# A change to a kernel

A Trainium2 kernel in raw Bass. Each change is traced through the code before it is run; then its result is given, and at the end why.

## The inputs

From the reference program:

~~~python
kernel_name = 'mk_adj_resnorm_d2_adj_r2_095f83'
~~~

The reference program's inputs, by name, type and shape:

~~~text
x: float32 [32, 256, 128]
adj: float32 [256, 256]
L0_gnn_W1: float32 [128, 128]
L0_gnn_b1: float32 [128]
L0_gnn_W2: float32 [128, 128]
L0_gnn_b2: float32 [128]
L1_gnn_Wg0: float32 [128, 128]
L1_gnn_bg0: float32 [128]
L1_gnn_Wg1: float32 [128, 128]
L1_gnn_bg1: float32 [128]
L1_gnn_Wih: float32 [4, 512, 128]
L1_gnn_Whh: float32 [4, 512, 128]
L1_gnn_bih: float32 [4, 512]
L1_gnn_bhh: float32 [4, 512]
~~~

## The kernel

This version passes the check below. Parts that the changes do not touch are left out, as marked.

~~~python
from contextlib import ExitStack
import concourse.bass as bass
from concourse import mybir
ALU = mybir.AluOpType
ACT = mybir.ActivationFunctionType
F32 = mybir.dt.float32
AX_X = mybir.AxisListType.X
P = 128
T = 2
N = T * P
LN_EPS = 1e-5
TINY = 1e-30
POINTS = 7
ROUNDS = 9
BIG = 1e38
FLOOR = 1e-37
DEFLATE = 8.0 * 2.0 ** -24
class Chain:
    def __init__(self, engine, sem, base=0):
        self.engine, self.sem, self.base, self.n = engine, sem, base, 0
    def post(self, ins):
        self.n += 1
        ins.then_inc(self.sem, 1)
    def wait(self, n):
        self.engine.wait_ge(self.sem, self.base + n)
    def __call__(self, ins):
        self.n += 1
        ins.then_inc(self.sem, 1)
        self.engine.wait_ge(self.sem, self.base + self.n)
def spectral_lstm_kernel(nc, x, adj, W1, b1, W2, b2, Wg0, bg0, Wg1, bg1, Wih, Whh, bih, bhh, out, DEBUG=None):
    B = x.shape[0]
    with ExitStack() as ctx:
        def sb(name, shape, dt=F32):
            return ctx.enter_context(nc.sbuf_tensor(name, shape, dt))
        def sem(name):
            return ctx.enter_context(nc.semaphore(name))
        banks = [ctx.enter_context(nc.psum_tensor(f"bank{i}", [P, 512], F32)) for i in range(8)]
        GR = 4
        H = P // 2
        adj_sb = sb("adj_sb", [P, T, N])
        adjT = sb("adjT", [P, T, N])
        ident = sb("ident", [P, P])
        ones = sb("ones", [P, P])
        one_col = sb("one_col", [P, 1])
        A = sb("A", [P, T, N + 1])
        I_vec = sb("I_vec", [P, T, N + 1])
        I_ = I_vec[:, :, 0:N]
# ... lines 48 to 52 left out
        QT = sb("QT", [P, T, N])
# ... lines 54 to 56 left out
        U = sb("U", [P, T, N])
        UT = sb("UT", [P, T, N])
        S = sb("S", [P, T, N])
# ... lines 60 to 70 left out
        NB = sb("NB", [P, N])
        junk = sb("junk", [P, T, N])
# ... lines 73 to 79 left out
        qtmp = sb("qtmp", [P, T, N])
# ... lines 81 to 83 left out
        F = GR * POINTS
# ... lines 85 to 107 left out
        Z = sb("Z", [P, T, N])
        ZT = sb("ZT", [P, T, N])
# ... lines 110 to 119 left out
        D = P
        C = B // 8
        CHUNKS = B // C
        CW = C * D
        xs = sb("xs", [P, T, B * D])
        G = sb("G", [P, T, B * D])
        W1s, W2s, Wg0s, Wg1s = (sb(n, [P, P]) for n in ("W1s", "W2s", "Wg0s", "Wg1s"))
        b1_bc = sb("b1_bc", [P, D])
        b2_bc = sb("b2_bc", [P, D])
        bg0_row = sb("bg0_row", [1, C, D])
        bg1_row = sb("bg1_row", [1, D])
        rsum_row = sb("rsum_row", [1, 2, N])
        wstage = [a_[:].rearrange("p n f -> p (n f)")[:, 0:2048] for a_ in (dx, q)]
        WT = [sb("WihT", [P, 16, P]), sb("WhhT", [P, 16, P])]
        bstage = sb("bstage", [16, 2, P])
        bias = sb("bias", [P, 16])
        xst = sb("xst", [P, T, CW])
        xT = sb("xT", [P, T, CW])
        xw = sb("xw", [P, T, CW])
        Ub2 = sb("Ub2", [P, T, D])
        rsumU = sb("rsumU", [P, T])
        rl = sb("rl", [P, T, CW])
        urT = sb("urT", [P, C, N])
        st6 = sb("st6", [P, T * C, 6])
        mvc = sb("mvc", [P, T * C, 2])
        MV = sb("MV", [P, T, B, 2])
        rstd = sb("rstd", [P, T, B])
        rsq = sb("rsq", [P, T, B])
        x1c = xst
        axT = urT
        h1 = rl
        ahT = sb("ahT", [P, C, N])
        hc = sb("hc", [P, C, N])
        dx_flat = dx[:].rearrange("p n f -> p (n f)")
        q_flat = q[:].rearrange("p n f -> p (n f)")
        gates = [a_[:, 0:2048].rearrange("p (g c) -> p g c", g=4) for a_ in (dx_flat, q_flat)]
        cell, prod, tcell = (dx_flat[:, 2048 + 512 * i:2560 + 512 * i] for i in range(3))
        hid = q_flat[:, 2048:2560]
        JOBS = []
        for half in range(2):
            one = hc[:].rearrange("p c n -> p (c n)")[:, half * 512:(half + 1) * 512]
            JOBS.append((1, 0, one, one, (512,)))
        for wd in (2, 3, 4):
            nw = N // wd
            for s_ in range(wd):
                seq = hc[:, :, s_:s_ + (nw - 1) * wd + 1:wd]
                JOBS.append((wd, s_, seq, seq if s_ == wd - 1 else None, (C, nw)))
        NJ = len(JOBS)
        GATES = [3 if s_ == 0 else 4 for _, s_, _, _, _ in JOBS]
        NG = sum(GATES)
        PR = sum(2 for _, s_, _, _, _ in JOBS if s_)
        def shaped(flat, shape):
            n = 1
            for k in shape:
                n *= k
            return flat[:, 0:n] if len(shape) == 1 else flat[:, 0:n].rearrange("p (c w) -> p c w", c=shape[0])
        (x_loaded, w_loaded, gw_loaded, wT_ready, wT_saved, bias_ready, rsum_ready, rsum_saved, xst_ready, xT_ready,
# ... lines 177 to 179 left out
         x2_stats, x2_root, out_ready, y_used, fin_link, prod_ready) = [sem(n) for n in (
# ... lines 181 to 184 left out
             "hT_ready, x2_ready, x2_stats, x2_root, out_ready, y_used, fin_link, prod_ready").split(", ")]
# ... lines 186 to 234 left out
        PHASES = [(k * 64, (k + 1) * 64, k * 64) for k in range(4)]
        HH = (21, 18)
        def hh_before(j, t0):
            return j * HH[0] if t0 == 0 else j * HH[1] + P * (HH[0] - HH[1])
        def qtmp_before(j, t0):
            return j * 2 if t0 == 0 else j + P
        MS_LINKS = 2 * (P - 1) + 14
        CONSTS = 8 + POINTS
        block = ctx.enter_context(nc.Block())
        @block.sync
        def _(sp):
            sp.dma_start(adj_sb[:], adj.rearrange("(t p) n -> p t n", p=P)).then_inc(loaded_adj, 16)
            for dst, src in ((W1s, W1), (W2s, W2), (Wg0s, Wg0), (Wg1s, Wg1)):
                sp.dma_start(dst[:], src).then_inc(w_loaded, 16)
            sp.dma_start(b1_bc[:], b1.partition_broadcast(P)).then_inc(w_loaded, 16)
            sp.dma_start(b2_bc[:], b2.partition_broadcast(P)).then_inc(w_loaded, 16)
            for k in range(C):
                sp.dma_start(bg0_row[:, k, :], bg0.unsqueeze(0)).then_inc(w_loaded, 16)
            sp.dma_start(bg1_row[:], bg1.unsqueeze(0)).then_inc(w_loaded, 16)
            for w_, (src, bsrc) in enumerate(((Wih, bih), (Whh, bhh))):
                sp.dma_start(wstage[w_].rearrange("p (k d) -> p k d", k=16),
                             src.rearrange("w (g r) d -> r (w g) d", r=P)).then_inc(gw_loaded, 16)
                sp.dma_start(bstage[:, w_, :], bsrc.rearrange("w (g r) -> (w g) r", r=P)).then_inc(gw_loaded, 16)
            for t in range(T):
                sp.dma_start(xs[:, t, :].rearrange("p (b d) -> p b d", b=B),
                             x[:, t * P:(t + 1) * P, :].rearrange("b p d -> p b d")).then_inc(x_loaded, 16)
            if not DEBUG:
                with sp.Fori(0, CHUNKS) as c:
                    sp.wait_ge(out_ready, (c + 1) * T * C)
                    for t in range(T):
                        sp.dma_start(out[bass.ds(c * C, C), t * P:(t + 1) * P, :].rearrange("b p d -> p b d"),
                                     xs[:, t, bass.ds(c * CW, CW)].rearrange("p (b d) -> p b d", b=C)
                                     ).then_inc(stored, 16)
                sp.wait_ge(stored, 16 * T * CHUNKS)
            if DEBUG:
                sp.wait_ge(U_saved, 2)
                o = out.rearrange("b n d -> (b n d)").rearrange("(t p c) -> p t c", p=P, t=T)
                things = {"U": U, "UT": UT, "Z": Z, "QT": QT}
                n = 0
                for i, nm in enumerate(("U", "UT", "Z", "QT")):
                    sp.dma_start(o[:, :, i * N:(i + 1) * N], things[nm][:]).then_inc(stored, 16)
                sp.dma_start(o[:, 0, 1024:1280], d_row[:]).then_inc(stored, 16)
                sp.dma_start(o[:, 1, 1024:1280], e_row[:]).then_inc(stored, 16)
                sp.dma_start(o[:, 0, 1280:1282], lo[:]).then_inc(stored, 16)
                sp.wait_ge(stored, 16 * 7)
        @block.gpsimd
        def _(pool):
            link = Chain(pool, pool_link)
            nc.gpsimd.memset(ones[:], 1.0).then_inc(consts, 1)
            nc.gpsimd.memset(one_col[:], 1.0).then_inc(consts, 1)
            nc.gpsimd.memset(eps_col[:], LN_EPS).then_inc(consts, 1)
            for k in range(POINTS):
                nc.gpsimd.memset(frac[:, k:k + 1], (k + 1) / (POINTS + 1)).then_inc(consts, 1)
            for i, ahead in enumerate((A_done, qtmp_ready, G_saved, aggb_ready, y_used, x2_ready)):
                nc.gpsimd.memset(credit[:, i:i + 1], 0.0).then_inc(ahead, 1)
            link(nc.gpsimd.memset(ident[:], 0.0))
            nc.gpsimd.affine_select(out=ident[:], in_=ident[:], compare_op=ALU.not_equal, fill=1.0, base=0,
                                    pattern=[[-1, P]], channel_multiplier=1).then_inc(consts, 1)
            link(nc.gpsimd.memset(I_vec[:], 0.0))
            nc.gpsimd.affine_select(out=I_, in_=I_, compare_op=ALU.not_equal, fill=1.0, base=0,
                                    pattern=[[P, T], [-1, N]], channel_multiplier=1).then_inc(consts, 1)
            link(nc.gpsimd.memset(below[:], 1.0))
            nc.gpsimd.affine_select(out=below[:], in_=below[:], compare_op=ALU.is_gt, fill=0.0, base=0,
                                    pattern=[[P, T], [-1, N + 1]], channel_multiplier=1).then_inc(consts, 1)
            link(nc.gpsimd.memset(lower_half[:], 1.0))
            nc.gpsimd.affine_select(out=lower_half[:], in_=lower_half[:], compare_op=ALU.is_gt, fill=0.0, base=H,
                                    pattern=[[0, 1]], channel_multiplier=-1).then_inc(consts, 1)
            link(nc.gpsimd.memset(swap[:], 0.0))
            link(nc.gpsimd.affine_select(out=swap[:], in_=swap[:], compare_op=ALU.not_equal, fill=1.0, base=-H,
                                         pattern=[[-1, P]], channel_multiplier=1))
            link(nc.gpsimd.affine_select(out=swap[:], in_=swap[:], compare_op=ALU.not_equal, fill=1.0, base=H,
                                         pattern=[[-1, P]], channel_multiplier=1))
            link(nc.gpsimd.tensor_copy(pair[:], swap[:]))
            nc.gpsimd.affine_select(out=pair[:], in_=pair[:], compare_op=ALU.not_equal, fill=1.0, base=0,
                                    pattern=[[-1, P]], channel_multiplier=1).then_inc(consts, 1)
            link(nc.gpsimd.memset(QT[:], 0.0))
            nc.gpsimd.affine_select(out=QT[:], in_=QT[:], compare_op=ALU.not_equal, fill=1.0, base=0,
                                    pattern=[[P, T], [-1, N]], channel_multiplier=1).then_inc(QT_done, 1)
            for j0, j1, c0 in PHASES:
                t0 = c0 // P
                with pool.Fori(j0, j1) as j:
                    for t in range(t0, T):
                        pool.wait_ge(qtmp_ready, 1 + qtmp_before(j, t0) + t - t0 + 1)
                        nc.gpsimd.tensor_tensor(QT[:, t, :], QT[:, t, :], qtmp[:, t, :],
                                                ALU.add).then_inc(QT_done, 1)
        @block.scalar
        def _(act):
# ... lines 322 to 332 left out
            for j0, j1, c0 in PHASES:
                t0 = c0 // P
                with act.Fori(j0, j1) as j:
# ... lines 336 to 341 left out
                    for t in range(t0, T):
                        nc.scalar.activation(qtmp[:, t, :], banks[5][:, 0:N], ACT.Copy,
                                             scale=parts[:, 0, t:t + 1]).then_inc(qtmp_ready, 1)
            act.wait_ge(x_loaded, 16 * T)
            with act.Fori(0, CHUNKS) as c:
                for t in range(T):
                    nc.scalar.activation(xst[:, t, :], xs[:, t, bass.ds(c * CW, CW)], ACT.Copy).then_inc(xst_ready, 1)
                for t in range(T):
                    act.wait_ge(xT_ready, c * T + t + 1)
                    nc.scalar.activation(xT[:, t, :], banks[1 + t][:, :], ACT.Copy).then_inc(xT_saved, 1)
                for t in range(T):
                    act.wait_ge(G_ready, c * T + t + 1)
                    nc.scalar.activation(G[:, t, bass.ds(c * CW, CW)], banks[3 + t][:, :],
                                         ACT.Copy).then_inc(G_saved, 1)
            act.wait_ge(Znorm_ready, 1)
            nc.scalar.activation(zr[:, 0:2], nsq[:], ACT.Sqrt).then_inc(Zroot_ready, 1)
            with act.Fori(0, CHUNKS) as c:
                for t in range(T):
                    act.wait_ge(aggb_ready, 1 + c * T + t + 1)
                    nc.scalar.activation(rl[:, t, :], rl[:, t, :], ACT.Relu).then_inc(relu_ready, 1)
                for t in range(T):
                    act.wait_ge(ur_ready, c * T + t + 1)
                    nc.scalar.activation(urT[:, 2 * t:2 * t + 2, :].rearrange("p c n -> p (c n)"),
                                         banks[2 + t][:, :], ACT.Copy).then_inc(ur_saved, 1)
            act.wait_ge(x1_stats, 1)
            nc.scalar.activation(rsq[:], MV[:, :, :, 1], ACT.Sqrt, bias=eps_col[:, 0:1]).then_inc(x1_root, 1)
            with act.Fori(0, CHUNKS) as c:
                for t in range(T):
                    act.wait_ge(ax_ready, c * T + t + 1)
                    nc.scalar.activation(axT[:, 2 * t:2 * t + 2, :].rearrange("p c n -> p (c n)"),
                                         banks[t][:, :], ACT.Copy).then_inc(ax_saved, 1)
                for t in range(T):
                    act.wait_ge(h1_ready, c * T + t + 1)
                    nc.scalar.activation(h1[:, t, :], banks[2 + t][:, :], ACT.Relu).then_inc(h1_saved, 1)
                for t in range(T):
                    act.wait_ge(ah_ready, c * T + t + 1)
                    nc.scalar.activation(ahT[:, 2 * t:2 * t + 2, :].rearrange("p c n -> p (c n)"),
                                         banks[4 + t][:, :], ACT.Copy).then_inc(ah_saved, 1)
                for t in range(T):
                    act.wait_ge(h2_ready, c * T + t + 1)
                    nc.scalar.activation(hc[:, 2 * t:2 * t + 2, :].rearrange("p c n -> p (c n)"),
                                         banks[6 + t][:, :], ACT.Relu).then_inc(h2_saved, 1)
                for k, (wd, step, _, _, shape) in enumerate(JOBS):
                    act.wait_ge(gates_ready, c * NJ + k + 1)
                    for g_, fn in ((0, ACT.Sigmoid), (2, ACT.Tanh), (1, ACT.Sigmoid), (3, ACT.Sigmoid)):
                        if g_ == 1 and step == 0:
                            continue
                        nc.scalar.activation(shaped(gates[k % 2][:, g_, :], shape),
                                             shaped(banks[4 * (k % 2) + g_][:, :], shape), fn,
                                             bias=bias[:, 4 * (wd - 1) + g_:4 * (wd - 1) + g_ + 1]
                                             ).then_inc(act_done, 1)
                    act.wait_ge(cell_ready, c * NJ + k + 1)
                    nc.scalar.activation(shaped(tcell, shape), shaped(cell, shape),
                                         ACT.Tanh).then_inc(tanh_ready, 1)
            act.wait_ge(x2_stats, 1)
            nc.scalar.activation(rsq[:], MV[:, :, :, 1], ACT.Sqrt, bias=eps_col[:, 0:1]).then_inc(x2_root, 1)
        @block.tensor
        def _(pe):
# ... lines 400 to 421 left out
            def over_rows(out_ap, lhs, rhs, t0):
                for t in range(t0, T):
                    ins = nc.tensor.matmul(out_ap, lhs(t), rhs(t), start=(t == t0), stop=(t == T - 1))
                return ins
# ... lines 426 to 489 left out
            def square(bank, lhsT, rhs):
                for m in range(T):
                    for k in range(T):
                        ins = nc.tensor.matmul(banks[bank][:, m * N:(m + 1) * N], lhsT[:, k, m * P:(m + 1) * P],
                                               rhs[:, k, :], start=(k == 0), stop=(k == T - 1))
                return ins
# ... lines 496 to 503 left out
            with pe.Fori(0, CHUNKS) as c:
# ... lines 505 to 518 left out
                pe.wait_ge(ur_saved, (c + 1) * T)
                pe.wait_ge(y_used, 1 + c * T)
                for t in range(T):
                    for b in range(C):
# ... lines 523 to 525 left out
            hidden = lambda shape: shaped(hid, shape)
            def gate_products(k, which, rhs, start, stop):
                wd, step, _, _, shape = JOBS[k]
                for g_ in (0, 2, 1, 3):
                    if g_ == 1 and step == 0:
                        continue
                    ins = nc.tensor.matmul(shaped(banks[4 * (k % 2) + g_][:, :], shape),
                                           WT[which][:, 4 * (wd - 1) + g_, :], rhs, start=start, stop=stop)
                return ins
            with pe.Fori(0, CHUNKS) as c:
                pe.wait_ge(x1c_ready, (c + 1) * T * C)
                for b in range(C):
                    o = banks[b // 2][:, b % 2 * N:(b % 2 + 1) * N]
                    for k in range(T):
                        ins = nc.tensor.matmul(o, x1c[:, k, b * P:(b + 1) * P], adjT[:, k, :], start=(k == 0),
                                               stop=(k == T - 1))
                    if b % 2:
                        ins.then_inc(ax_ready, 1)
                pe.wait_ge(ax_saved, (c + 1) * T)
                for t in range(T):
                    nc.tensor.matmul(banks[2 + t][:, :], rsum_row[:, 0, t * P:(t + 1) * P],
                                     bg0_row[:].rearrange("o c d -> o (c d)"), start=True, stop=False,
                                     skip_group_check=True)
                    for b in range(C):
                        ins = nc.tensor.matmul(banks[2 + t][:, b * P:(b + 1) * P], axT[:, b, t * P:(t + 1) * P],
                                               Wg0s[:], start=False, stop=(b == C - 1), skip_group_check=True)
                    ins.then_inc(h1_ready, 1)
                pe.wait_ge(h1_saved, (c + 1) * T)
                pe.wait_ge(x2_ready, 1 + c * T)
                for b in range(C):
                    o = banks[4 + b // 2][:, b % 2 * N:(b % 2 + 1) * N]
                    for k in range(T):
                        ins = nc.tensor.matmul(o, h1[:, k, b * P:(b + 1) * P], adjT[:, k, :], start=(k == 0),
                                               stop=(k == T - 1))
                    if b % 2:
                        ins.then_inc(ah_ready, 1)
                pe.wait_ge(ah_saved, (c + 1) * T)
                for t in range(T):
                    nc.tensor.matmul(banks[6 + t][:, :], bg1_row[:], rsum_row[:].rearrange("o c n -> o (c n)"),
                                     start=True, stop=False)
                    nc.tensor.matmul(banks[6 + t][:, :], Wg1s[:],
                                     ahT[:, 2 * t:2 * t + 2, :].rearrange("p c n -> p (c n)"),
                                     start=False, stop=True).then_inc(h2_ready, 1)
                pe.wait_ge(h2_saved, (c + 1) * T)
                for k, (wd, step, seq, dst, shape) in enumerate(JOBS):
                    if k >= 2 and step == 0:
                        pe.wait_ge(hid_ready, c * NJ + k)
                    if k >= 2:
                        pe.wait_ge(act_done, c * NG + sum(GATES[:k - 1]))
                    ins = gate_products(k, 0, seq, True, step == 0)
                    if step > 0:
                        pe.wait_ge(hid_ready, c * NJ + k)
                        ins = gate_products(k, 1, hidden(shape), False, True)
                    ins.then_inc(gates_ready, 1)
                pe.wait_ge(hid_ready, (c + 1) * NJ)
                for t in range(T):
                    for b in range(C):
                        ins = nc.tensor.transpose(banks[4 + t][:, b * P:(b + 1) * P], hc[:, b, t * P:(t + 1) * P],
                                                  ident[:])
                    ins.then_inc(hT_ready, 1)
        @block.vector
        def _(dve):
            V = nc.vector
# ... lines 589 to 591 left out
            for t in range(T):
                dve.wait_ge(adjT_ready, t + 1)
                V.tensor_copy(adjT[:, t, :], banks[t][:, 0:N]).then_inc(adjT_saved, 1)
            dve.wait_ge(adjT_saved, T)
            link(V.tensor_tensor(S[:], adj_sb[:], adjT[:], ALU.add))
# ... lines 597 to 731 left out
            def pivots(chain, steps, shifted, pivot, width_):
                for i in range(1, steps):
                    chain(V.reciprocal(inv[:, 0:width_], pivot(i - 1)))
                    chain(V.scalar_tensor_tensor(out=pivot(i), in0=inv[:, 0:width_], scalar=e2d[:, i:i + 1],
                                                 in1=shifted(i), op0=ALU.mult, op1=ALU.add))
# ... lines 737 to 833 left out
            K = N // 16 - 1
# ... lines 835 to 842 left out
            def spread(row):
                return row.unsqueeze(1).to_broadcast([P, T, K])
            def every16(first):
                return slice(first, first + 16 * (K - 1) + 1, 16)
# ... lines 847 to 891 left out
            for i, dst in enumerate((U, UT)):
                dve.wait_ge(Uraw_ready, i + 1)
                V.tensor_copy(dst[:].rearrange("p t n -> p (t n)"), banks[2 + i][:, :]).then_inc(Uraw_saved, 1)
            dve.wait_ge(gram_ready, 1)
            vec(V.tensor_scalar(wk[:], I_, 1.5, None, ALU.mult))
# ... lines 897 to 899 left out
            for i, dst in enumerate((U, UT)):
                dve.wait_ge(U_ready, i + 1)
                V.tensor_copy(dst[:].rearrange("p t n -> p (t n)"), banks[5 + i][:, :]).then_inc(U_saved, 1)
            net = Chain(dve, net_link)
            dve.wait_ge(U_saved, 2)
# ... lines 905 to 909 left out
            def stats(chain, c):
                for t in range(T):
                    for b in range(C):
                        V.bn_stats(st6[:, t * C + b, :], xw[:, t, b * D:(b + 1) * D]).then_inc(chain.sem, 1)
                        chain.n += 1
                dve.wait_ge(chain.sem, chain.base + chain.n)
                for t in range(T):
                    V.tensor_scalar(xs[:, t, bass.ds(c * CW, CW)], xw[:, t, :], 1.0, None,
                                    ALU.mult).then_inc(chain.sem, 1)
                for i in range(T * C):
                    V.bn_aggr(mvc[:, i, :], st6[:, i, :]).then_inc(chain.sem, 1)
                chain.n += T + T * C
                dve.wait_ge(chain.sem, chain.base + chain.n)
                chain(V.tensor_scalar(MV[:, :, bass.ds(c * C, C), :].rearrange("p t c k -> p t (c k)"),
                                      mvc[:].rearrange("p (t c) k -> p t (c k)", t=T), 1.0, None, ALU.mult))
            def over_batches(tile):
                return tile.unsqueeze(1).to_broadcast([P, C, D])
            STATS = 2 * T * C + T + 1
            with dve.Fori(0, CHUNKS) as c:
# ... lines 929 to 934 left out
                for t in range(T):
                    dve.wait_ge(y_ready, c * T + t + 1)
                    here = xs[:, t, bass.ds(c * CW, CW)]
                    V.tensor_tensor(xw[:, t, :], here, banks[4 + t][:, :], ALU.add).then_inc(y_used, 1)
                    dve.wait_ge(y_used, 1 + c * T + t + 1)
                    here = xw[:, t, :].rearrange("p (c d) -> p c d", c=C)
                    net(V.tensor_tensor(here, here, over_batches(Ub2[:, t, :]), ALU.add))
# ... lines 942 to 946 left out
            FIN = T + STATS
            with dve.Fori(0, CHUNKS) as c:
                fin = Chain(dve, fin_link, 1 + c * FIN)
                for t in range(T):
                    for b in range(C):
                        here = xs[:, t, bass.ds(c * CW + b * D, D)]
                        V.tensor_scalar(x1c[:, t, b * D:(b + 1) * D], here, MV[:, t, bass.ds(c * C + b, 1), 0],
                                        rstd[:, t, bass.ds(c * C + b, 1)], ALU.subtract,
                                        ALU.mult).then_inc(x1c_ready, 1)
                dve.wait_ge(x1c_ready, (c + 1) * T * C)
                for t in range(T):
                    fin(V.tensor_scalar(xs[:, t, bass.ds(c * CW, CW)], x1c[:, t, :], 1.0, None, ALU.mult))
                done = 0
                for k, (wd, step, _, dst, shape) in enumerate(JOBS):
                    g_ = [shaped(gates[k % 2][:, i, :], shape) for i in range(4)]
                    cl = shaped(cell, shape)
                    pr = shaped(prod, shape)
                    dve.wait_ge(act_done, c * NG + done + 2)
                    if step == 0:
                        V.tensor_tensor(cl, g_[0], g_[2], ALU.mult).then_inc(cell_ready, 1)
                    else:
                        V.tensor_tensor(pr, g_[0], g_[2], ALU.mult).then_inc(prod_ready, 1)
                        dve.wait_ge(act_done, c * NG + done + 3)
                        V.tensor_tensor(cl, cl, g_[1], ALU.mult).then_inc(prod_ready, 1)
                        dve.wait_ge(prod_ready, c * PR + sum(2 for i in range(k + 1) if JOBS[i][1]))
                        V.tensor_tensor(cl, cl, pr, ALU.add).then_inc(cell_ready, 1)
                    done += GATES[k]
                    dve.wait_ge(act_done, c * NG + done)
                    dve.wait_ge(tanh_ready, c * NJ + k + 1)
                    V.tensor_tensor(shaped(hid, shape) if dst is None else dst, g_[3],
                                    shaped(tcell, shape), ALU.mult).then_inc(hid_ready, 1)
                for t in range(T):
                    dve.wait_ge(hT_ready, c * T + t + 1)
                    here = xs[:, t, bass.ds(c * CW, CW)]
                    V.tensor_tensor(xw[:, t, :], here, banks[4 + t][:, :], ALU.add).then_inc(x2_ready, 1)
                dve.wait_ge(x2_ready, 1 + (c + 1) * T)
                stats(fin, c)
                assert fin.n == FIN
            V.tensor_copy(sm[:, 0:1], sm[:, 1:2]).then_inc(x2_stats, 1)
            dve.wait_ge(x2_root, 1)
            V.reciprocal(rstd[:], rsq[:]).then_inc(x2_stats, 1)
            dve.wait_ge(x2_stats, 2)
            with dve.Fori(0, CHUNKS) as c:
                for t in range(T):
                    for b in range(C):
                        here = xs[:, t, bass.ds(c * CW + b * D, D)]
                        ins = V.tensor_scalar(here, here, MV[:, t, bass.ds(c * C + b, 1), 0],
                                              rstd[:, t, bass.ds(c * C + b, 1)], ALU.subtract, ALU.mult)
                        ins.then_inc(out_ready, 1)
_INS = ['x', 'adj', 'L0_gnn_W1', 'L0_gnn_b1', 'L0_gnn_W2', 'L0_gnn_b2', 'L1_gnn_Wg0', 'L1_gnn_bg0', 'L1_gnn_Wg1',
        'L1_gnn_bg1', 'L1_gnn_Wih', 'L1_gnn_Whh', 'L1_gnn_bih', 'L1_gnn_bhh']
def kernel(**inputs):
# ... lines 999 to 1004 left out
    for name in _INS:
        a = _np.ascontiguousarray(inputs[name])
        arrays[f"in_{name}_dram"] = a
        args.append(nc.dram_tensor(f"in_{name}_dram", a.shape, _mybir.dt.from_np(a.dtype), kind="ExternalInput").ap())
    args.append(nc.dram_tensor("out_0_dram", inputs['x'].shape, F32, kind="ExternalOutput").ap())
# ... lines 1010 to 1013 left out
~~~

## The check

Each version is built for the chip and then run in the instruction-level simulator with its race detector on. The run must end, and the outputs must be finite and agree with the reference within bounds. A version can fail by a data race, a semaphore race, a deadlock, NaN or inf, wrong values, a read of memory that it has not written, or a refusal by the build. The simulator fills memory that was never written with NaN and refuses most reads of bytes that still belong to an earlier tile.

## Change 1, to the kernel above

~~~diff
--- before.py
+++ after.py
@@ -145,29 +145,45 @@
         MV = sb("MV", [P, T, B, 2])
         rstd = sb("rstd", [P, T, B])
         rsq = sb("rsq", [P, T, B])
-        x1c = xst
-        axT = urT
-        h1 = rl
-        ahT = sb("ahT", [P, C, N])
-        hc = sb("hc", [P, C, N])
+        spare = iter(G[:].rearrange("p t n -> p (t n)")[:, i * T * CW:(i + 1) * T * CW] for i in range(8))
+        def tiles(flat):
+            return flat.rearrange("p (t n) -> p t n", t=T)
+        def sequences(flat):
+            return flat.rearrange("p (c n) -> p c n", c=C)
+        x1c = [xst, tiles(next(spare))]
+        h1 = [rl, tiles(next(spare))]
+        xws = [xw, tiles(next(spare))]
+        axT = [urT, sequences(next(spare))]
+        ahT = [sequences(next(spare)) for _ in range(2)]
+        hc = [sequences(next(spare)) for _ in range(2)]
         dx_flat = dx[:].rearrange("p n f -> p (n f)")
         q_flat = q[:].rearrange("p n f -> p (n f)")
-        gates = [a_[:, 0:2048].rearrange("p (g c) -> p g c", g=4) for a_ in (dx_flat, q_flat)]
-        cell, prod, tcell = (dx_flat[:, 2048 + 512 * i:2560 + 512 * i] for i in range(3))
-        hid = q_flat[:, 2048:2560]
+        gates, cell, prod, tcell = [], [], [], []
+        for flat in (dx_flat, q_flat):
+            gates.append(flat[:, 0:2048].rearrange("p (g c) -> p g c", g=4))
+            for i, buf in enumerate((cell, prod, tcell)):
+                buf.append(flat[:, 2048 + 512 * i:2560 + 512 * i])
+        hid = [m[:].rearrange("p t n -> p (t n)") for m in (junk, qtmp)]
         JOBS = []
         for half in range(2):
-            one = hc[:].rearrange("p c n -> p (c n)")[:, half * 512:(half + 1) * 512]
-            JOBS.append((1, 0, one, one, (512,)))
+            JOBS.append((1, 0, lambda h, half=half: h.rearrange("p c n -> p (c n)")[:, half * 512:(half + 1) * 512],
+                         True, (512,)))
         for wd in (2, 3, 4):
             nw = N // wd
             for s_ in range(wd):
-                seq = hc[:, :, s_:s_ + (nw - 1) * wd + 1:wd]
-                JOBS.append((wd, s_, seq, seq if s_ == wd - 1 else None, (C, nw)))
+                JOBS.append((wd, s_, lambda h, s_=s_, wd=wd, nw=nw: h[:, :, s_:s_ + (nw - 1) * wd + 1:wd],
+                             s_ == wd - 1, (C, nw)))
         NJ = len(JOBS)
         GATES = [3 if s_ == 0 else 4 for _, s_, _, _, _ in JOBS]
         NG = sum(GATES)
-        PR = sum(2 for _, s_, _, _, _ in JOBS if s_)
+        PAIRS = CHUNKS // 2
+        def jobs_before(i, k, s):
+            return i * 2 * NJ + 2 * k + s
+        def acts_before(i, k, s):
+            return i * 2 * NG + 2 * sum(GATES[:k]) + s * GATES[k]
+        def prods_before(i, k, s):
+            later = [2 if step else 0 for _, step, _, _, _ in JOBS]
+            return i * 2 * sum(later) + 2 * sum(later[:k]) + s * later[k]
         def shaped(flat, shape):
             n = 1
             for k in shape:
@@ -177,12 +193,13 @@
          xT_saved, G_ready, G_saved, net_link, Ub2_ready, agg_ready, aggb_ready, relu_ready, ur_ready, ur_saved,
          y_ready, x1_stats, x1_root, x1c_ready, ax_ready, ax_saved, h1_ready, h1_saved, ah_ready, ah_saved,
          h2_ready, h2_saved, gates_ready, act_done, cell_ready, tanh_ready, hid_ready, hT_ready, x2_ready,
-         x2_stats, x2_root, out_ready, y_used, fin_link, prod_ready) = [sem(n) for n in (
+         x2_stats, x2_root, out_ready, y_used, fin_link, prod_ready,
+         x1s_ready) = [sem(n) for n in (
              "x_loaded, w_loaded, gw_loaded, wT_ready, wT_saved, bias_ready, rsum_ready, rsum_saved, xst_ready, "
              "xT_ready, xT_saved, G_ready, G_saved, net_link, Ub2_ready, agg_ready, aggb_ready, relu_ready, "
              "ur_ready, ur_saved, y_ready, x1_stats, x1_root, x1c_ready, ax_ready, ax_saved, h1_ready, h1_saved, "
              "ah_ready, ah_saved, h2_ready, h2_saved, gates_ready, act_done, cell_ready, tanh_ready, hid_ready, "
-             "hT_ready, x2_ready, x2_stats, x2_root, out_ready, y_used, fin_link, prod_ready").split(", ")]
+             "hT_ready, x2_ready, x2_stats, x2_root, out_ready, y_used, fin_link, prod_ready, x1s_ready").split(", ")]
         loaded_adj = sem("loaded_adj")
         consts = sem("consts")
         pool_link = sem("pool_link")
@@ -365,34 +382,47 @@
                                          banks[2 + t][:, :], ACT.Copy).then_inc(ur_saved, 1)
             act.wait_ge(x1_stats, 1)
             nc.scalar.activation(rsq[:], MV[:, :, :, 1], ACT.Sqrt, bias=eps_col[:, 0:1]).then_inc(x1_root, 1)
-            with act.Fori(0, CHUNKS) as c:
-                for t in range(T):
-                    act.wait_ge(ax_ready, c * T + t + 1)
-                    nc.scalar.activation(axT[:, 2 * t:2 * t + 2, :].rearrange("p c n -> p (c n)"),
-                                         banks[t][:, :], ACT.Copy).then_inc(ax_saved, 1)
-                for t in range(T):
-                    act.wait_ge(h1_ready, c * T + t + 1)
-                    nc.scalar.activation(h1[:, t, :], banks[2 + t][:, :], ACT.Relu).then_inc(h1_saved, 1)
-                for t in range(T):
-                    act.wait_ge(ah_ready, c * T + t + 1)
-                    nc.scalar.activation(ahT[:, 2 * t:2 * t + 2, :].rearrange("p c n -> p (c n)"),
-                                         banks[4 + t][:, :], ACT.Copy).then_inc(ah_saved, 1)
-                for t in range(T):
-                    act.wait_ge(h2_ready, c * T + t + 1)
-                    nc.scalar.activation(hc[:, 2 * t:2 * t + 2, :].rearrange("p c n -> p (c n)"),
-                                         banks[6 + t][:, :], ACT.Relu).then_inc(h2_saved, 1)
+            with act.Fori(0, PAIRS) as i:
+                for s in range(2):
+                    if s == 0:
+                        act.wait_ge(x1c_ready, (i + 1) * 2 * T * C)
+                    for t in range(T):
+                        nc.scalar.activation(x1c[s][:, t, :], xs[:, t, bass.ds(i * (2 * CW) + s * CW, CW)],
+                                             ACT.Copy).then_inc(x1s_ready, 1)
+                for s in range(2):
+                    for t in range(T):
+                        act.wait_ge(ax_ready, (i * 2 + s) * T + t + 1)
+                        nc.scalar.activation(axT[s][:, 2 * t:2 * t + 2, :].rearrange("p c n -> p (c n)"),
+                                             banks[4 * s + 2 + t][:, :], ACT.Copy).then_inc(ax_saved, 1)
+                for s in range(2):
+                    for t in range(T):
+                        act.wait_ge(h1_ready, (i * 2 + s) * T + t + 1)
+                        nc.scalar.activation(h1[s][:, t, :], banks[4 * s + t][:, :], ACT.Relu).then_inc(h1_saved, 1)
+                for s in range(2):
+                    for t in range(T):
+                        act.wait_ge(ah_ready, (i * 2 + s) * T + t + 1)
+                        nc.scalar.activation(ahT[s][:, 2 * t:2 * t + 2, :].rearrange("p c n -> p (c n)"),
+                                             banks[4 * s + 2 + t][:, :], ACT.Copy).then_inc(ah_saved, 1)
+                for s in range(2):
+                    for t in range(T):
+                        act.wait_ge(h2_ready, (i * 2 + s) * T + t + 1)
+                        nc.scalar.activation(hc[s][:, 2 * t:2 * t + 2, :].rearrange("p c n -> p (c n)"),
+                                             banks[4 * s + t][:, :], ACT.Relu).then_inc(h2_saved, 1)
                 for k, (wd, step, _, _, shape) in enumerate(JOBS):
-                    act.wait_ge(gates_ready, c * NJ + k + 1)
-                    for g_, fn in ((0, ACT.Sigmoid), (2, ACT.Tanh), (1, ACT.Sigmoid), (3, ACT.Sigmoid)):
-                        if g_ == 1 and step == 0:
-                            continue
-                        nc.scalar.activation(shaped(gates[k % 2][:, g_, :], shape),
-                                             shaped(banks[4 * (k % 2) + g_][:, :], shape), fn,
-                                             bias=bias[:, 4 * (wd - 1) + g_:4 * (wd - 1) + g_ + 1]
-                                             ).then_inc(act_done, 1)
-                    act.wait_ge(cell_ready, c * NJ + k + 1)
-                    nc.scalar.activation(shaped(tcell, shape), shaped(cell, shape),
-                                         ACT.Tanh).then_inc(tanh_ready, 1)
+                    for s in range(2):
+                        act.wait_ge(gates_ready, jobs_before(i, k, s) + 1)
+                        if k == 1:
+                            act.wait_ge(hid_ready, jobs_before(i, 0, s) + 1)
+                        for g_, fn in ((0, ACT.Sigmoid), (2, ACT.Tanh), (1, ACT.Sigmoid), (3, ACT.Sigmoid)):
+                            if g_ == 1 and step == 0:
+                                continue
+                            nc.scalar.activation(shaped(gates[s][:, g_, :], shape),
+                                                 shaped(banks[4 * s + g_][:, :], shape), fn,
+                                                 bias=bias[:, 4 * (wd - 1) + g_:4 * (wd - 1) + g_ + 1]
+                                                 ).then_inc(act_done, 1)
+                        act.wait_ge(cell_ready, jobs_before(i, k, s) + 1)
+                        nc.scalar.activation(shaped(tcell[s], shape), shaped(cell[s], shape),
+                                             ACT.Tanh).then_inc(tanh_ready, 1)
             act.wait_ge(x2_stats, 1)
             nc.scalar.activation(rsq[:], MV[:, :, :, 1], ACT.Sqrt, bias=eps_col[:, 0:1]).then_inc(x2_root, 1)
         @block.tensor
@@ -523,66 +553,69 @@
                         ins = nc.tensor.matmul(banks[4 + t][:, b * P:(b + 1) * P], urT[:, b, t * P:(t + 1) * P],
                                                W2s[:], start=True, stop=True)
                     ins.then_inc(y_ready, 1)
-            hidden = lambda shape: shaped(hid, shape)
-            def gate_products(k, which, rhs, start, stop):
+            def gate_products(k, s, which, rhs, start, stop):
                 wd, step, _, _, shape = JOBS[k]
                 for g_ in (0, 2, 1, 3):
                     if g_ == 1 and step == 0:
                         continue
-                    ins = nc.tensor.matmul(shaped(banks[4 * (k % 2) + g_][:, :], shape),
+                    ins = nc.tensor.matmul(shaped(banks[4 * s + g_][:, :], shape),
                                            WT[which][:, 4 * (wd - 1) + g_, :], rhs, start=start, stop=stop)
                 return ins
-            with pe.Fori(0, CHUNKS) as c:
-                pe.wait_ge(x1c_ready, (c + 1) * T * C)
+            def times_adj(src, s, done):
                 for b in range(C):
-                    o = banks[b // 2][:, b % 2 * N:(b % 2 + 1) * N]
+                    o = banks[4 * s + 2 + b // 2][:, b % 2 * N:(b % 2 + 1) * N]
                     for k in range(T):
-                        ins = nc.tensor.matmul(o, x1c[:, k, b * P:(b + 1) * P], adjT[:, k, :], start=(k == 0),
+                        ins = nc.tensor.matmul(o, src[:, k, b * P:(b + 1) * P], adjT[:, k, :], start=(k == 0),
                                                stop=(k == T - 1))
                     if b % 2:
-                        ins.then_inc(ax_ready, 1)
-                pe.wait_ge(ax_saved, (c + 1) * T)
-                for t in range(T):
-                    nc.tensor.matmul(banks[2 + t][:, :], rsum_row[:, 0, t * P:(t + 1) * P],
-                                     bg0_row[:].rearrange("o c d -> o (c d)"), start=True, stop=False,
-                                     skip_group_check=True)
-                    for b in range(C):
-                        ins = nc.tensor.matmul(banks[2 + t][:, b * P:(b + 1) * P], axT[:, b, t * P:(t + 1) * P],
-                                               Wg0s[:], start=False, stop=(b == C - 1), skip_group_check=True)
-                    ins.then_inc(h1_ready, 1)
-                pe.wait_ge(h1_saved, (c + 1) * T)
-                pe.wait_ge(x2_ready, 1 + c * T)
-                for b in range(C):
-                    o = banks[4 + b // 2][:, b % 2 * N:(b % 2 + 1) * N]
-                    for k in range(T):
-                        ins = nc.tensor.matmul(o, h1[:, k, b * P:(b + 1) * P], adjT[:, k, :], start=(k == 0),
-                                               stop=(k == T - 1))
-                    if b % 2:
-                        ins.then_inc(ah_ready, 1)
-                pe.wait_ge(ah_saved, (c + 1) * T)
-                for t in range(T):
-                    nc.tensor.matmul(banks[6 + t][:, :], bg1_row[:], rsum_row[:].rearrange("o c n -> o (c n)"),
-                                     start=True, stop=False)
-                    nc.tensor.matmul(banks[6 + t][:, :], Wg1s[:],
-                                     ahT[:, 2 * t:2 * t + 2, :].rearrange("p c n -> p (c n)"),
-                                     start=False, stop=True).then_inc(h2_ready, 1)
-                pe.wait_ge(h2_saved, (c + 1) * T)
-                for k, (wd, step, seq, dst, shape) in enumerate(JOBS):
-                    if k >= 2 and step == 0:
-                        pe.wait_ge(hid_ready, c * NJ + k)
-                    if k >= 2:
-                        pe.wait_ge(act_done, c * NG + sum(GATES[:k - 1]))
-                    ins = gate_products(k, 0, seq, True, step == 0)
-                    if step > 0:
-                        pe.wait_ge(hid_ready, c * NJ + k)
-                        ins = gate_products(k, 1, hidden(shape), False, True)
-                    ins.then_inc(gates_ready, 1)
-                pe.wait_ge(hid_ready, (c + 1) * NJ)
-                for t in range(T):
-                    for b in range(C):
-                        ins = nc.tensor.transpose(banks[4 + t][:, b * P:(b + 1) * P], hc[:, b, t * P:(t + 1) * P],
-                                                  ident[:])
-                    ins.then_inc(hT_ready, 1)
+                        ins.then_inc(done, 1)
+            with pe.Fori(0, PAIRS) as i:
+                for s in range(2):
+                    pe.wait_ge(x1s_ready, (i * 2 + s + 1) * T)
+                    times_adj(x1c[s], s, ax_ready)
+                for s in range(2):
+                    pe.wait_ge(ax_saved, (i * 2 + s + 1) * T)
+                    pe.wait_ge(x2_ready, 1 + i * (2 * T))
+                    for t in range(T):
+                        nc.tensor.matmul(banks[4 * s + t][:, :], rsum_row[:, 0, t * P:(t + 1) * P],
+                                         bg0_row[:].rearrange("o c d -> o (c d)"), start=True, stop=False,
+                                         skip_group_check=True)
+                        for b in range(C):
+                            ins = nc.tensor.matmul(banks[4 * s + t][:, b * P:(b + 1) * P],
+                                                   axT[s][:, b, t * P:(t + 1) * P], Wg0s[:], start=False,
+                                                   stop=(b == C - 1), skip_group_check=True)
+                        ins.then_inc(h1_ready, 1)
+                for s in range(2):
+                    pe.wait_ge(h1_saved, (i * 2 + s + 1) * T)
+                    times_adj(h1[s], s, ah_ready)
+                for s in range(2):
+                    pe.wait_ge(ah_saved, (i * 2 + s + 1) * T)
+                    for t in range(T):
+                        nc.tensor.matmul(banks[4 * s + t][:, :], bg1_row[:], rsum_row[:].rearrange("o c n -> o (c n)"),
+                                         start=True, stop=False)
+                        nc.tensor.matmul(banks[4 * s + t][:, :], Wg1s[:],
+                                         ahT[s][:, 2 * t:2 * t + 2, :].rearrange("p c n -> p (c n)"),
+                                         start=False, stop=True).then_inc(h2_ready, 1)
+                for k, (wd, step, seq, _, shape) in enumerate(JOBS):
+                    for s in range(2):
+                        if k == 0:
+                            pe.wait_ge(h2_saved, (i * 2 + s + 1) * T)
+                        else:
+                            pe.wait_ge(act_done, acts_before(i, k - 1, s) + GATES[k - 1])
+                        if k >= 2 and step == 0:
+                            pe.wait_ge(hid_ready, jobs_before(i, k - 1, s) + 1)
+                        ins = gate_products(k, s, 0, seq(hc[s]), True, step == 0)
+                        if step > 0:
+                            pe.wait_ge(hid_ready, jobs_before(i, k - 1, s) + 1)
+                            ins = gate_products(k, s, 1, shaped(hid[s], shape), False, True)
+                        ins.then_inc(gates_ready, 1)
+                for s in range(2):
+                    pe.wait_ge(hid_ready, jobs_before(i, NJ - 1, s) + 1)
+                    for t in range(T):
+                        for b in range(C):
+                            ins = nc.tensor.transpose(banks[4 * s + t][:, b * P:(b + 1) * P],
+                                                      hc[s][:, b, t * P:(t + 1) * P], ident[:])
+                        ins.then_inc(hT_ready, 1)
         @block.vector
         def _(dve):
             V = nc.vector
@@ -907,7 +940,7 @@
                 net(V.tensor_reduce(rsumU[:, t:t + 1], U[:, t, :], AX_X, ALU.add))
                 net(V.tensor_scalar(Ub2[:, t, :], b2_bc[:], rsumU[:, t:t + 1], None, ALU.mult))
             before = net.n
-            def stats(chain, c):
+            def stats(chain, c, xw=xw):
                 for t in range(T):
                     for b in range(C):
                         V.bn_stats(st6[:, t * C + b, :], xw[:, t, b * D:(b + 1) * D]).then_inc(chain.sem, 1)
@@ -944,44 +977,42 @@
             dve.wait_ge(x1_root, 1)
             fin = Chain(dve, fin_link)
             fin(V.reciprocal(rstd[:], rsq[:]))
-            FIN = T + STATS
             with dve.Fori(0, CHUNKS) as c:
-                fin = Chain(dve, fin_link, 1 + c * FIN)
                 for t in range(T):
                     for b in range(C):
                         here = xs[:, t, bass.ds(c * CW + b * D, D)]
-                        V.tensor_scalar(x1c[:, t, b * D:(b + 1) * D], here, MV[:, t, bass.ds(c * C + b, 1), 0],
+                        V.tensor_scalar(here, here, MV[:, t, bass.ds(c * C + b, 1), 0],
                                         rstd[:, t, bass.ds(c * C + b, 1)], ALU.subtract,
                                         ALU.mult).then_inc(x1c_ready, 1)
-                dve.wait_ge(x1c_ready, (c + 1) * T * C)
-                for t in range(T):
-                    fin(V.tensor_scalar(xs[:, t, bass.ds(c * CW, CW)], x1c[:, t, :], 1.0, None, ALU.mult))
-                done = 0
-                for k, (wd, step, _, dst, shape) in enumerate(JOBS):
-                    g_ = [shaped(gates[k % 2][:, i, :], shape) for i in range(4)]
-                    cl = shaped(cell, shape)
-                    pr = shaped(prod, shape)
-                    dve.wait_ge(act_done, c * NG + done + 2)
-                    if step == 0:
-                        V.tensor_tensor(cl, g_[0], g_[2], ALU.mult).then_inc(cell_ready, 1)
-                    else:
-                        V.tensor_tensor(pr, g_[0], g_[2], ALU.mult).then_inc(prod_ready, 1)
-                        dve.wait_ge(act_done, c * NG + done + 3)
-                        V.tensor_tensor(cl, cl, g_[1], ALU.mult).then_inc(prod_ready, 1)
-                        dve.wait_ge(prod_ready, c * PR + sum(2 for i in range(k + 1) if JOBS[i][1]))
-                        V.tensor_tensor(cl, cl, pr, ALU.add).then_inc(cell_ready, 1)
-                    done += GATES[k]
-                    dve.wait_ge(act_done, c * NG + done)
-                    dve.wait_ge(tanh_ready, c * NJ + k + 1)
-                    V.tensor_tensor(shaped(hid, shape) if dst is None else dst, g_[3],
-                                    shaped(tcell, shape), ALU.mult).then_inc(hid_ready, 1)
-                for t in range(T):
-                    dve.wait_ge(hT_ready, c * T + t + 1)
-                    here = xs[:, t, bass.ds(c * CW, CW)]
-                    V.tensor_tensor(xw[:, t, :], here, banks[4 + t][:, :], ALU.add).then_inc(x2_ready, 1)
-                dve.wait_ge(x2_ready, 1 + (c + 1) * T)
-                stats(fin, c)
-                assert fin.n == FIN
+            dve.wait_ge(x1c_ready, T * B)
+            with dve.Fori(0, PAIRS) as i:
+                for k, (wd, step, seq, kept, shape) in enumerate(JOBS):
+                    for s in range(2):
+                        g_ = [shaped(gates[s][:, m, :], shape) for m in range(4)]
+                        cl, pr = shaped(cell[s], shape), shaped(prod[s], shape)
+                        acts = acts_before(i, k, s)
+                        dve.wait_ge(act_done, acts + 2)
+                        if step == 0:
+                            V.tensor_tensor(cl, g_[0], g_[2], ALU.mult).then_inc(cell_ready, 1)
+                        else:
+                            V.tensor_tensor(pr, g_[0], g_[2], ALU.mult).then_inc(prod_ready, 1)
+                            dve.wait_ge(act_done, acts + 3)
+                            V.tensor_tensor(cl, cl, g_[1], ALU.mult).then_inc(prod_ready, 1)
+                            dve.wait_ge(prod_ready, prods_before(i, k, s) + 2)
+                            V.tensor_tensor(cl, cl, pr, ALU.add).then_inc(cell_ready, 1)
+                        dve.wait_ge(act_done, acts + GATES[k])
+                        dve.wait_ge(tanh_ready, jobs_before(i, k, s) + 1)
+                        V.tensor_tensor(seq(hc[s]) if kept else shaped(hid[s], shape), g_[3],
+                                        shaped(tcell[s], shape), ALU.mult).then_inc(hid_ready, 1)
+                for s in range(2):
+                    for t in range(T):
+                        dve.wait_ge(hT_ready, (i * 2 + s) * T + t + 1)
+                        here = xs[:, t, bass.ds(i * (2 * CW) + s * CW, CW)]
+                        V.tensor_tensor(xws[s][:, t, :], here, banks[4 * s + t][:, :],
+                                        ALU.add).then_inc(x2_ready, 1)
+                for s in range(2):
+                    dve.wait_ge(x2_ready, 1 + (i * 2 + s + 1) * T)
+                    stats(Chain(dve, fin_link, 1 + (i * 2 + s) * STATS), i * 2 + s, xws[s])
             V.tensor_copy(sm[:, 0:1], sm[:, 1:2]).then_inc(x2_stats, 1)
             dve.wait_ge(x2_root, 1)
             V.reciprocal(rstd[:], rsq[:]).then_inc(x2_stats, 1)
~~~

### Trace

1. Hunks in order.
   - Buffers: `G` is cut into eight slots, `spare`. `x1c`, `h1`, `xws`, `axT`, `ahT` and `hc` become pairs; `gates`, `cell`, `prod` and `tcell` take halves in `dx_flat` and `q_flat`; `hid` moves to `junk` and `qtmp`.
   - `JOBS` holds lambdas and a kept flag. `jobs_before`, `acts_before` and `prods_before` replace `PR`.
   - Semaphore `x1s_ready` is added.
   - Scalar: pair loop, x1c copies from `xs`, banks `4*s+...`, an extra `hid_ready` wait at `k == 1`.
   - Tensor: pair loop, `times_adj` on banks `4s+2,4s+3`, the rest on `4s,4s+1`, gates on `4s..4s+3`.
   - Vector: `stats` takes `xw`; in-place normalisation of `xs`; pair loop; fin counts without `T`.

2. Sizes. `hc` halves of 512 cover C*N, and a PSUM bank of 512 equals CW=C*128, so C=4, B=32, CHUNKS=8, PAIRS=4. `G` flat is 2*4096=8192, exactly eight slots of 1024. Consumers: x1c, h1, xws, axT one each, ahT two, hc two, total 8. No `next` runs dry, no two names overlap, and two old 4 KiB tiles vanish.

3. Do `q_flat[:, 2048+1024:3584]` columns exist? The old code used 2560 of `q` and 3584 of `dx`. The declarations are in left-out lines. 3584 = 128*28 with F=28, so `dx` may be exactly that; the shape of `q` is not printed and nothing shows it smaller. This stays a residual doubt.

4. Is `G` dead when reused? Its last readers are the aggregation matmuls before `y_ready`. Vector reaches the x1 normalisation only after `y_ready` for c=7, and Scalar's first write to `x1c[1]` waits `x1c_ready` >= 16. `xws[1]` and `hc` writes come later still. Closed. `qtmp`: its Pool readers precede Q's use in building U, and so every layer-1 step, where `hid` reuses it. `junk` has its accesses in left-out lines, none printed in this stage.

5. In-place normalisation. `V.tensor_scalar(here, here, ...)` posts 8 per chunk, 64 in all; `T * B` = 64. Scalar for i=0 waits 16, i=1 32, i=3 64: exactly chunks 2i, 2i+1. Vector normalises chunk 2 while Scalar reads chunk 0: different columns. `rstd` was waited on by `fin(...)`. `MV` is overwritten only after `dve.wait_ge(x1c_ready, T * B)`. Does `stats` overwrite an `xs` chunk that Scalar still reads? Pair i's copies precede x1s, ax, ..., hT of that pair, which Vector waited on; pair i+1 copies touch other columns. Closed.

6. Bank use over a pair, s=0 (s=1 adds 4). ax writes 2,3 after `x1s_ready` (2i+1)*2; for i>0 Tensor had already waited on `hid_ready` of job 10, and Vector had waited on all its `act_done`, so Scalar's gate reads of 2,3 are over. h1 writes 0,1 after `pe.wait_ge(x2_ready, 1 + i * (2 * T))`: i=0 gives 1 (the memset credit), i=1 gives 5, i=3 gives 13, meaning all four hT reads of the prior pair are done, banks 4,5 included. For i=0, x1s already follows Vector's y reads. ah writes 2,3 after both `ax_saved` waits. h2 writes 0,1 after `h1_saved`. Job 0 writes 0,2,3 after `h2_saved` and `ah_saved`. hT writes 0,1 after the last `hid_ready`. No bank has two engines at once.

7. Accumulation bits. The Trainium skill's PSUM page says a first matmul clears the bits of the whole bank on its quadrants. In `times_adj`, column halves run one group to the end before the next, so a clear hurts nothing. In h1 only the bias matmul starts and the four others add. In gates, first and second products of one bank have no other start in that bank between them, since each gate uses its own bank, `4*s+g_`.

8. Gate counters. NJ=11, GATES=[3,3,3,4,3,4,4,3,4,4,4], NG=39. `acts_before(0,0,1)`=3, `(0,1,0)`=6, `(0,3,1)`=18+4=22; `(1,0,0)`=78=2*39. Scalar emits in that k,s order. `jobs_before(0,10,1)+1`=22, next pair starts at 22. `later` sums to 12; `prods_before(0,3,0)`=0, `+2` covers its two products; `(0,3,1)`=2; pair 1 starts at 24. All match emission. Each semaphore here is raised by one engine in order, apart from the old credits.

9. Reuse of `gates[s]` on every job, where the old code alternated. Scalar's write at (k,s) must follow Vector's read of `g_[3]` at (k-1,s). For k>=2 Tensor waits on `hid_ready(k-1,s)` before `gates_ready`, with step zero or not. For k=1 Tensor does not, but `if k == 1: act.wait_ge(hid_ready, jobs_before(i, 0, s) + 1)` does it. For k=0 of the next pair, the transposes waited job 10. `tcell[s]` is covered likewise. `cell[s]` at a new step 0 is overwritten after Vector's `tanh_ready` wait for k-1. `prod[s]` readers completed before that same tanh.

10. hc and hid order. Job 2 reads columns 0::2 after hid job 1; job 1 reads the half that job 0 does not write. Job 3's first product reads 1::2 before its own kept write. Job 4 waits job 3. `hid[s]` rewritten at job k follows `gates_ready(k)`, hence Tensor's read. Next pair's `hc[s]` Relu waits `h2_ready`, issued after the transposes; the Trainium skill states matmuls complete in program order.

11. Cycles? Tensor (k,0) needs Scalar and Vector (k-1,0); Scalar (k-1,1) needs Tensor (k-1,1), already issued, and `cell_ready(k-1,1)`, which Vector reaches after `tanh_ready(k-1,0)`, posted earlier. At k=1, hid(0,0) follows tanh(0,0), posted before. Pair i+1's `x2_ready` comes from hT of pair i before `stats`. No loop.

12. Fin. `fin_link` is 1 after the reciprocal. STATS = 16+2+1 = 19 and `stats` posts 8+2+8+1=19. Bases 1, 20, ..., 134. `fin` in the x1 loop is gone, so dropping `T` is consistent. `st6`, `mvc` and `xws[s]` are waited on inside before reuse. The default `xw=xw` leaves the layer-0 call unchanged.

13. Leftover names: `PR`, `FIN`, `hidden` and `dst` have no printed remaining use; lambdas bind their loop values by default arguments. New Scalar reads and Vector operands are SBUF or PSUM, fp32, partition 0, legal for both.

14. Weighing: no fault is found. The riskiest new access is the single `gates[s]` per stream at k=1, closed by the `hid_ready` wait there. The remaining doubt is the unseen length of `q`. Forecast: it passes.

Verdict before the run: it passes the check (chance of passing: 88 in 100).

### Result

The version passed the check.

## Why change 1 passed

A near version deadlocked:

~~~text
DeadlockException: Deadlock detected!
simulate(): machine quiescent with 51 timeline(s) still parked — deadlock:
  core 0 I-1055: parked on SemWait { wait: SyncWait { sync_type: semaphore, id: 138, ant_name: Some("x2_ready"), wait_mode: sem_ge_reg, wait_value: None, wait_reg: Some("PE_tmp_1052") }, receive_overhead_ns: 29 }
  core 0 I-456: parked on SemWait { wait: SyncWait { sync_type: semaphore, id: 126, ant_name: Some("h1_ready"), wait_mode: sem_ge_reg, wait_value: None, wait_reg: Some("Activation_tmp_443") }, receive_overhead_ns: 8 }
[cut]
~~~

From that version to this one:

~~~diff
--- before.py
+++ after.py
@@ -576,5 +576,5 @@
                 for s in range(2):
                     pe.wait_ge(ax_saved, (i * 2 + s + 1) * T)
-                    pe.wait_ge(x2_ready, 1 + (i * 2 + s) * T)
+                    pe.wait_ge(x2_ready, 1 + i * (2 * T))
                     for t in range(T):
                         nc.tensor.matmul(banks[4 * s + t][:, :], rsum_row[:, 0, t * P:(t + 1) * P],
~~~

The place closest to failure is Tensor's wait before the h1 products, `pe.wait_ge(x2_ready, 1 + i * (2 * T))`. Vector raises `x2_ready` only when it reads the `hT_ready` transposes at the end of a pair, so inside pair 0 the semaphore holds just the one memset credit. The passing line asks 1 of both streams in pair 0, then 5, 9 and 13: the credit plus four reads for each finished pair. Those reads cover banks 0, 1, 4 and 5 before h1 overwrites them.

The near version asked `1 + (i * 2 + s) * T`. At i=0, s=1 that is 3. The missing two increments need Vector's reads, which need transposes that Tensor issues later in the same pair, so Tensor waits on its own later work. The message shows a wait through `PE_tmp_1052` on `x2_ready` and Scalar parked on `h1_ready`. It gives no value; likely this is pair 0, stream 1, with Scalar wanting 3 on `h1_ready` after the first stream's 2.

The deciding rule comes from the code: a wait may ask only for increments that do not depend on the waiting engine's later instructions. The near run confirms it. No chip run is shown.

The trace in hindsight. The forecast was right. Step 6 decided it, by counting 1, 5 and 13 for `x2_ready` and tying them to the prior pair's reads; step 11 adds that those reads come from pair i.

One side remark is false. Step 13 says `dst` has "no printed remaining use"; the loops `for i, dst in enumerate((U, UT))` still use it, as their own variable, harmlessly.

The other counts hold: `NG` 39, 78 per pair, 12 products, 19 per `stats`, last base 134.

Step 3's doubt about the length of `q` is settled for the checker by the clean build and run. Step 4 rested on left-out lines for `G`'s last readers and for `junk`.

To carry over. When a loop is changed to run two chunks per trip, recount every wait whose increments come only at the end of a trip: inside the first trip, a wait that must be passed before those increments can come may ask only for the initial credit, in both streams.
